# A change to a kernel

A Trainium2 kernel in raw Bass. Each change is traced through the code before it is run; then its result is given, and at the end why.

## The inputs

From the reference program:

~~~python
kernel_name = 'mk_adaln_ffn_d2_seqx_r8_7aae25'
~~~

The reference program's inputs, by name, type and shape:

~~~text
x: float32 [32, 32, 512]
condB_codebook: float32 [32]
itok_B_0_23: int32 [32]
L0_cond_weight: float32 [512, 512]
L0_cond_scale_log: float32 [512, 4, 1]
L0_cond_lora_A: float32 [64, 512]
L0_cond_lora_B: float32 [512, 64]
L0_ffn_weight_q4: int32 [8192, 16]
L0_ffn_weight_scale: float32 [8192, 1]
L0_ffn_bias: float32 [512]
L1_cond_W: float32 [512, 512]
L1_cond_b: float32 [512]
L1_cond_lora_As: float32 [32, 512, 16]
L1_cond_lora_Bs: float32 [32, 16, 512]
L1_ffn_W_gate: float16 [1792, 512]
L1_ffn_W_up: float16 [1792, 512]
L1_ffn_W_down: float16 [512, 1792]
~~~

## The kernel

This version passes the check below. Parts that the changes do not touch are left out, as marked.

~~~python
from contextlib import ExitStack
import concourse.bass as bass
from concourse import mybir
F32 = mybir.dt.float32
F32R = mybir.dt.float32r
F16 = mybir.dt.float16
BF16 = mybir.dt.bfloat16
I32 = mybir.dt.int32
ALU = mybir.AluOpType
ACT = mybir.ActivationFunctionType
AX_X = mybir.AxisListType.X
P = 128
T = 1024
D = 512
KT = D // P
NH = 2
N = T // NH
CODES = 32
CG = 4
RANK0 = 64
LORA0 = 32.0 / 64.0
GRP = 32
WARM_START = 4
WARM_MORE = 5
WARM_FILL = 3
TINY = 1e-8
R1 = 16
LORA1 = 32.0 / 16.0
SLOTS = 32
B = 32
TB = T // B
GB = P // R1
NG = B // GB
TG = GB * TB
M = 1792
MT = M // P
LAST_STORES = ((0, 0, 2), (0, 2, 2), (1, 0, 2), (1, 2, 1), (1, 3, 1))
HALVES = (slice(0, N // 2), slice(N // 2, N))
C_ID = 0
C_TRI = C_ID + P
C_IOTA = C_TRI + CODES
C_BM = C_IOTA + CODES
C_N = C_BM + TG
FIXED = 6
LOW, HIGH = slice(0, 2), slice(2, 4)
RING_LOW = ((0, LOW), (1, LOW), (0, HIGH), (1, HIGH), (0, LOW), (1, LOW))
RING_HIGH = ((0, LOW), (0, HIGH), (1, LOW), (1, HIGH), (0, HIGH), (1, LOW))
def build_program(nc, a, out):
    ctx = ExitStack()
    with ctx:
        def sb(name, shape, dt, stack=ctx):
            return stack.enter_context(nc.sbuf_tensor(name, shape, dt))
        def sem(name):
            return ctx.enter_context(nc.semaphore(name))
        con = sb("con", [P, C_N], F32)
        ones = sb("ones", [CODES, P], F32)
        codes_in = sb("codes_in", [1, CODES + 1], F32)
        half = sb("half", [P, CODES], F32)
        code = sb("code", [P, CODES], F32)
        peak = sb("peak", [P, 1], F32)
# ... lines 61 to 83 left out
        slot = sb("slot", [P, NG + 1], I32)
# ... lines 85 to 96 left out
        def zone(name, size, *uses):
            got = []
            for use in uses:
                with ExitStack() as part:
                    got.append([sb(n, s, d, part) for n, s, d in use])
            sb(name, [P, size], F32)
            return got
        (w2t_hi, w2t_lo), (bd_hi, bd_lo) = zone(
            "zone_w2t", 2 * KT * D,
            [("w2t_hi", [P, KT - 1, D], F32R), ("w2t_lo", [P, KT - 1, D], F32R)],
            [("bd_hi", [P, NG, D], F32R), ("bd_lo", [P, NG, D], F32R)])
        (above,), (w01_hi, w01_lo), (ad_hi, ad_lo) = zone(
            "zone_above", 2 * KT * D,
            [("above", [P, 2, KT, D], F32R)],
            [("w01_hi", [P, KT, D], F32R), ("w01_lo", [P, KT, D], F32R)],
            [("ad_hi", [P, KT, D], F32R), ("ad_lo", [P, KT, D], F32R)])
        (w0, q, w2t, dsb), (w01,), (wc_hi, wc_lo, wd_raw), (gu_w, d_w) = zone(
            "zone_l0", 4 * KT * D,
            [("w0", [P, KT, D], F32), ("q", [P, KT, D], F32), ("w2t", [P, KT, D], F32), ("dsb", [P, KT, D], F32)],
            [("w01", [P, KT, D], F32)],
            [("wc_hi", [P, KT, D], F32R), ("wc_lo", [P, KT, D], F32R), ("wd_raw", [P, MT, D], F16)],
            [("gu_w", [P, 2, 2, KT, P], F32R), ("d_w", [P, 2, D], F32R)])
        (lora, idle, _, q4, s2, lev), (x_hi, x_lo), (c_hi, c_lo) = zone(
            "zone_x", 2 * KT * T,
            [("lora", [P, 2 * D], F32), ("idle", [P, N], BF16),
             ("beside_x_hi", [P, KT * T - 2 * D - N // 2], F32),
             ("q4", [P, 2, D], I32), ("s2", [P, 2, D], F32), ("lev", [P, KT, D], I32)],
            [("x_hi", [P, KT, T], F32R), ("x_lo", [P, KT, T], F32R)],
            [("c_hi", [P, KT, T], F32R), ("c_lo", [P, KT, T], F32R)])
        ((w1_raw, ad_raw, bd_raw), (x1_hi, x1_lo), (h, h_hi, h_lo, gact)) = zone(
            "zone_x1", 2 * KT * T,
            [("w1_raw", [P, KT, D], F32), ("ad_raw", [P, B, KT * R1], F32), ("bd_raw", [P, NG, D], F32)],
            [("x1_hi", [P, KT, T], F32R), ("x1_lo", [P, KT, T], F32R)],
            [("h", [P, 2, N], F32), ("h_hi", [P, 2, N], F32R), ("h_lo", [P, 2, N], F32R),
             ("gact", [P, 2, N], F32)])
        bank = [ctx.enter_context(nc.psum_tensor(f"bank{i}", [P, N], F32)) for i in range(8)]
        acc, delta, wc = bank[0:4], bank[4:8], bank[4:8]
        codes_in_ready, con_in, slog_in, lora_in, q4_in, s2_in = (sem(n) for n in (
            "codes_in_ready", "con_in", "slog_in", "lora_in", "q4_in", "s2_in"))
        w0_in = [sem(f"w0_in{i}") for i in range(KT)]
        x_in = [sem(f"x_in{i}") for i in range(KT)]
        w1_in, slot_in, bias_in, gate_up_in, down_in = (sem(n) for n in (
            "w1_in", "slot_in", "bias_in", "gate_up_in", "down_in"))
        ad_in, ad_late_in, slots_in, mask_in = sem("ad_in"), sem("ad_late_in"), sem("slots_in"), sem("mask_in")
        bd_in = [sem(f"bd_in{i}") for i in range(NG)]
        stored = sem("stored")
        names = ("tiny", "ones_set", "idle_set", "codes_made", "code_read", "sum_done", "last_done", "scale_made",
                 "rscale_made", "base_made", "delta_made", "dsb_made", "q_sum", "q_made", "above_low", "above_high",
                 "diag_made", "diag_act", "diag_pool", "diag_first", "lora_padded", "low_used", "high_used", "place_made", "jump_made",
                 "levels", "w2t_made", "coded_made", "quant", "w01_hi_made", "w01_lo_made", "w2t_hi_made",
                 "w2t_lo_made", "row_made", "x_hi_made", "x_lo_made", "w1_hi_made", "w1_lo_made", "bd_hi_made",
                 "bd_lo_made", "ad_hi_made", "ad_lo_made", "wc_done", "wc_hi_made", "wc_lo_made", "x1_done",
                 "x1_made", "x1_hi_made", "x1_lo_made", "low_done", "ad_m_made", "ad_mhi_made", "ad_mlo_made",
                 "c_done", "c_hi_made", "c_lo_made", "gu_w_made", "d_w_made", "gate_done", "up_done",
                 "gact_made", "h_made", "h_hi_made", "h_lo_made", "down_done", "out_made", "jump_read",
                 "jump_hi_made", "jump_lo_made", "pairs_made")
        s = {n: sem(n) for n in names}
        block = ctx.enter_context(nc.Block())
        @block.sync
        def _(sp):
            sp.dma_start(codes_in[0:1, 0:CODES], a["codebook"]).then_inc(codes_in_ready, 16)
            sp.dma_start(lora[0:RANK0, :], a["lora"]).then_inc(lora_in, 16)
            for t in range(KT):
                sp.dma_start(w0[:, t, :], a["w0"][t]).then_inc(w0_in[t], 16)
            sp.dma_start(q4[:, :, :], a["q4"].rearrange("(w p) n -> p w n", p=P)).then_inc(q4_in, 16)
            for w in range(2):
                src = a["s2"][w * 8:(w + 1) * 8, :].unsqueeze(1).to_broadcast([8, 16, D])
                sp.dma_start(s2[:, w, :], src).then_inc(s2_in, 16)
            sp.dma_start(slots[:, :], a["slots"]).then_inc(slots_in, 16)
            for k in range(KT):
                sp.dma_start(x[:, k, :], a["x"][k * P:(k + 1) * P, :]).then_inc(x_in[k], 16)
            sp.dma_start(w1_raw[:, :, :], a["w1"].rearrange("(k p) n -> p k n", p=P)).then_inc(w1_in, 16)
            sp.dma_start(slot[:, :], a["slot"]).then_inc(slot_in, 16)
            sp.dma_start(con[:, C_BM:C_N], a["con"][:, C_BM:C_N]).then_inc(mask_in, 16)
            sp.dma_start(bias0[:, :], a["bias0"]).then_inc(bias_in, 16)
            sp.dma_start(bias1[:, :], a["bias1"]).then_inc(bias_in, 16)
            sp.wait_ge(slots_in, 16)
            for b in range(B // 2):
                slot_of = sp.value_load(slots[0:1, b:b + 1], min_val=0, max_val=SLOTS - 1)
                sp.dma_start(ad_raw[:, b, :], a["lora1_a"][bass.ds(slot_of, 1), :, :].rearrange("o p n -> (o p) n")
                             ).then_inc(ad_in, 16)
            sp.dma_start(wg_raw[:, :, :], a["wg"].rearrange("(k p) m -> p k m", p=P)).then_inc(gate_up_in, 16)
            sp.dma_start(wu_raw[:, :, :], a["wu"].rearrange("(k p) m -> p k m", p=P)).then_inc(gate_up_in, 16)
            sp.wait_ge(s["wc_done"], KT)
            sp.dma_start(wd_raw[:, :, :], a["wd"].rearrange("(t p) n -> p t n", p=P)).then_inc(down_in, 16)
            for m in range(KT):
                sp.wait_ge(s["out_made"], m + 1)
                sp.dma_start(out[m * P:(m + 1) * P, 0:N], x[:, m, 0:N]).then_inc(stored, 16)
            for i, m, count in LAST_STORES:
                sp.wait_ge(s["out_made"], KT + KT * i + m + count)
                at = slice(N + HALVES[i].start, N + HALVES[i].stop)
                sp.dma_start(out[m * P:(m + count) * P, at].rearrange("(m p) n -> p m n", p=P),
                             x[:, m:m + count, at]).then_inc(stored, 16)
            sp.wait_ge(stored, 16 * (KT + len(LAST_STORES)))
        @block.gpsimd
        def _(pool):
            pool.memset(lora[RANK0:P, :], 0.0).then_inc(s["lora_padded"], 1)
            pool.wait_ge(s["lora_padded"], 1)
            def fixed_part(e, i, src, col):
                pool.tensor_scalar(diag_fixed[:, e, i, :], con[:, C_ID:C_ID + P], src[:, col:col + 1], None, ALU.mult
                                   ).then_inc(s["diag_pool"], 1)
            pool.wait_ge(con_in, 16)
            pool.wait_ge(s["jump_read"], 1)
            fixed_part(2, 0, jump, CODES + 2)
            pool.wait_ge(s["jump_lo_made"], 1)
            fixed_part(2, 1, jump_lo, 2)
            fixed_part(3, 0, jump, CODES + 3)
            fixed_part(3, 1, jump_lo, 3)
            pool.wait_ge(slots_in, 16)
            for b in range(B // 2, B):
                slot_of = pool.value_load(slots[0:1, b:b + 1], min_val=0, max_val=SLOTS - 1)
                pool.dma_start(ad_raw[:, b, :], a["lora1_a"][bass.ds(slot_of, 1), :, :].rearrange("o p n -> (o p) n")
                               ).then_inc(ad_late_in, 16)
            pool.wait_ge(slot_in, 16)
            pool.tensor_scalar(row16[:, :], slot[:, 0:NG], float(R1), 0.0, ALU.mult, ALU.add).then_inc(s["row_made"], 1)
            pool.wait_ge(s["row_made"], 1)
            pool.tensor_tensor(row[:, :], row16[:, :], slot[:, NG:NG + 1].to_broadcast([P, NG]), ALU.add
                               ).then_inc(s["row_made"], 1)
            pool.wait_ge(s["row_made"], 2)
            for g in range(NG):
                pool.indirect_dma_start(bd_raw[:, g, :], None, a["lora1_b"],
                                        bass.IndirectOffsetOnAxis(ap=row[:, g:g + 1], axis=0)).then_inc(bd_in[g], 16)
        @block.scalar
        def _(act):
# ... lines 221 to 226 left out
            def diagonal_part(i, col, parity):
                src, at = (jump, col + CODES) if i == 0 else (jump_lo, col)
                act.activation(diag[:, parity, i, :], con[:, C_ID:C_ID + P], ACT.Copy,
                               scale=src[:, bass.ds(at, 1)]).then_inc(s["diag_made"], 1)
            def diagonal(e, col, parity):
                act.wait_ge(s["high_used"], e - 5)
                diagonal_part(0, col, parity)
                diagonal_part(1, col, parity)
            def fixed_part(e, i, src, col):
                act.activation(diag_fixed[:, e, i, :], con[:, C_ID:C_ID + P], ACT.Copy, scale=src[:, col:col + 1]
                               ).then_inc(s["diag_act"], 1)
            def lora_scaled(t):
                act.wait_ge(s["q_sum"], t + 1)
                act.activation(dsb[:, t, :], delta[t][:, :], ACT.Copy, scale=LORA0).then_inc(s["dsb_made"], 1)
            def by_scale(t):
                act.wait_ge(s["q_sum"], t + 1)
                for g in range(CG):
                    at = slice(g * P, (g + 1) * P)
                    ins = act.activation(q[:, t, at], q[:, t, at], ACT.Copy, scale=rscale[:, t * CG + g:t * CG + g + 1])
                ins.then_inc(s["q_made"], 1)
            act.wait_ge(con_in, 16)
            act.wait_ge(s["jump_made"], 1)
            act.activation(jump[:, :], bank[1][:, 0:2 * CODES], ACT.Copy).then_inc(s["jump_read"], 1)
            act.activation(jump_hi[:, :], bank[1][:, CODES:2 * CODES], ACT.Copy).then_inc(s["jump_hi_made"], 1)
            act.wait_ge(s["jump_read"], 1)
            fixed_part(1, 0, jump, CODES + 1)
# ... lines 253 to 269 left out
            def w2t_high(t):
                act.wait_ge(s["w2t_made"], t + 1)
                act.activation(w2t_hi[:, t - 1, :], w2t[:, t, :], ACT.Copy).then_inc(s["w2t_hi_made"], 1)
            def coded(t):
                if t < 2:
                    act.wait_ge(s["low_used"], 2 * more + 6)
                else:
                    act.wait_ge(s["high_used"], 2 * more + 8)
                for g in range(CG):
                    at, col = slice(g * P, (g + 1) * P), slice(t * CG + g, t * CG + g + 1)
                    ins = act.activation(w01[:, t, at], acc[t][:, at], ACT.Identity, bias=base0[:, col],
                                         scale=scale[:, col])
                ins.then_inc(s["coded_made"], 1)
            def w01_high(t):
                act.wait_ge(s["quant"], t + 1)
                act.activation(w01_hi[:, t, :], w01[:, t, :], ACT.Copy).then_inc(s["w01_hi_made"], 1)
            def x_high(n, k):
                act.wait_ge(x_in[k], 16)
                act.activation(x_hi[:, k, n * N:(n + 1) * N], x[:, k, n * N:(n + 1) * N], ACT.Copy
                               ).then_inc(s["x_hi_made"], 1)
            def w1_high(k):
                act.activation(w1_hi[:, k, :], w1_raw[:, k, :], ACT.Copy).then_inc(s["w1_hi_made"], 1)
            act.wait_ge(s["base_made"], 1)
            coded(0)
# ... lines 294 to 307 left out
            for k in range(KT):
                act.wait_ge(s["wc_done"], k + 1)
                act.wait_ge(s["w01_lo_made"], KT - 1)
                act.activation(wc_hi[:, k, :], wc[k][:, :], ACT.Copy, scale=2.0 / 15.0).then_inc(s["wc_hi_made"], 1)
            for k in range(KT):
                x_high(1, k)
            w1_high(2)
            w1_high(3)
            for k in range(KT):
# ... lines 317 to 319 left out
                act.activation(ad_hi[:, k, :].rearrange("p (b r) -> p b r", r=R1), ad_raw[:, :, k * R1:(k + 1) * R1],
                               ACT.Copy).then_inc(s["ad_hi_made"], 1)
            for g in range(NG):
                act.wait_ge(bd_in[g], 16)
                act.activation(bd_hi[:, g, :], bd_raw[:, g, :], ACT.Copy).then_inc(s["bd_hi_made"], 1)
            act.activation(spare[:, 1:2], ones[:, 0:1], ACT.Silu)
            act.wait_ge(s["w1_lo_made"], KT)
            act.wait_ge(s["ad_lo_made"], KT)
            act.wait_ge(s["bd_lo_made"], NG)
            def x1_high(i):
                n, m = i // KT, i % KT
                act.wait_ge(s["x1_made"], i + 1)
                act.activation(x1_hi[:, m, n * N:(n + 1) * N], x[:, m, n * N:(n + 1) * N], ACT.Copy
                               ).then_inc(s["x1_hi_made"], 1)
            def low_high(n):
                act.wait_ge(s["ad_m_made"], n + 1)
                if n:
                    act.wait_ge(s["c_done"], KT)
                act.activation(ad_mhi[:, :], ad_m[:, :], ACT.Copy).then_inc(s["ad_mhi_made"], 1)
            def c_high(i):
                n, m = i // KT, i % KT
                act.wait_ge(s["c_done"], i + 1)
                act.activation(c_hi[:, m, n * N:(n + 1) * N], bank[KT * n + m][:, :], ACT.Identity,
                               bias=bias1[:, m:m + 1]).then_inc(s["c_hi_made"], 1)
# ... lines 344 to 349 left out
            low_high(1)
            act.wait_ge(gate_up_in, 32)
            def gate_weights(u, parity, col, first=False):
                if not first:
                    act.wait_ge(s["gate_done"], u - 1)
                act.activation(gu_w[:, parity, 0, :, :], wg_raw[:, :, bass.ds(col, P)], ACT.Copy
                               ).then_inc(s["gu_w_made"], 1)
            def up_weights(u, parity, col, first=False):
                if not first:
                    act.wait_ge(s["up_done"], u - 1)
                act.activation(gu_w[:, parity, 1, :, :], wu_raw[:, :, bass.ds(col, P)], ACT.Copy
                               ).then_inc(s["gu_w_made"], 1)
            for u in range(2):
                gate_weights(u, u, u * P, True)
                up_weights(u, u, u * P, True)
            for m in range(KT, 2 * KT):
                c_high(m)
            def hidden_last(u, parity):
                act.wait_ge(s["h_made"], u - 1)
                act.wait_ge(s["down_done"], u - 1)
                for i, tok in enumerate(HALVES):
                    act.wait_ge(s["gate_done"], u + 1 + i)
                    act.activation(gact[:, parity, tok], bank[2 - 2 * i][:, tok], ACT.Silu
                                   ).then_inc(s["gact_made"], 1)
                    act.wait_ge(s["h_made"], u + 1 + i)
                    act.activation(h_hi[:, parity, tok], h[:, parity, tok], ACT.Copy).then_inc(s["h_hi_made"], 1)
            def hidden(u, col2, parity, more=True):
                act.wait_ge(s["gate_done"], u + 1)
                if not (isinstance(u, int) and u < 2):
                    act.wait_ge(s["h_made"], u - 1)
                act.activation(gact[:, parity, :], bank[2 * parity][:, :], ACT.Silu).then_inc(s["gact_made"], 1)
                if more:
                    gate_weights(u + 2, parity, col2)
                act.wait_ge(s["h_made"], u + 1)
                if not (isinstance(u, int) and u < 2):
                    act.wait_ge(s["down_done"], u - 1)
                act.activation(h_hi[:, parity, :], h[:, parity, :], ACT.Copy).then_inc(s["h_hi_made"], 1)
                if more:
                    up_weights(u + 2, parity, col2)
            act.wait_ge(s["c_done"], 2 * KT)
            for n in range(NH):
                base = n * MT
                hidden(base, 2 * P, 0)
                hidden(base + 1, 3 * P, 1)
                with act.Fori(1, MT // 2 - 1) as i:
                    hidden(base + 2 * i, i * (2 * P) + 2 * P, 0)
                    hidden(base + 2 * i + 1, i * (2 * P) + 3 * P, 1)
                hidden(base + MT - 2, 0, 0, n == 0)
                if n == 0:
                    hidden(base + MT - 1, P, 1)
# ... lines 400 to 402 left out
        def _(dve):
            steps = [0]
            def mark(ins):
                steps[0] += 1
                ins.then_inc(s["tiny"], 1)
                return steps[0]
            def after(number):
                dve.wait_ge(s["tiny"], number)
            def link(ins):
                after(mark(ins))
# ... lines 413 to 423 left out
            half_made = mark(dve.tensor_scalar(half[:, :], codes, rpeak[:, 0:1], 0.5, ALU.mult, ALU.mult))
            dve.tensor_scalar(code[:, :], codes, rpeak[:, 0:1], None, ALU.mult).then_inc(s["code_read"], 1)
            after(half_made)
            bound_made = mark(dve.tensor_tensor(bound[:, 1:CODES], half[:, 0:CODES - 1], half[:, 1:CODES], ALU.add))
# ... lines 428 to 448 left out
            def diagonal_sum(col, i, src, mask):
                return dve.scalar_tensor_tensor(out=pick[:, i, :], in0=src[0:CODES, :], scalar=1.0,
                                                in1=con[0:CODES, mask:mask + CODES], op0=ALU.mult, op1=ALU.mult,
                                                accum_out=col[:, :])
# ... lines 453 to 466 left out
            dve.tensor_scalar(place[:, CODES:2 * CODES], iota, rank[:, 0:1], step_c[:, 0:1], ALU.is_equal,
                              ALU.mult).then_inc(s["place_made"], 1)
            after(count_made)
            dve.tensor_scalar(njump[:, :], peak[:, :], -5.0, 2.0, ALU.add, ALU.max).then_inc(s["pairs_made"], 1)
            def add_lora(t):
                dve.wait_ge(w0_in[t], 16)
                dve.wait_ge(s["delta_made"], t + 1)
                return dve.scalar_tensor_tensor(out=q[:, t, :], in0=delta[t][:, :], scalar=LORA0, in1=w0[:, t, :],
                                                op0=ALU.mult, op1=ALU.add).then_inc(s["q_sum"], 1)
            def first_part(i, src, col):
                dve.tensor_scalar(diag_fixed[:, 0, i, :], con[:, C_ID:C_ID + P], src[:, col:col + 1], None, ALU.mult
                                  ).then_inc(s["diag_first"], 1)
            def levels(high):
                w = lev[:, high:KT:2, :]
                if high:
                    dve.tensor_scalar(w, q4[:, :, :], 4, 15, ALU.logical_shift_right, ALU.bitwise_and
                                      ).then_inc(s["levels"], 1)
                else:
                    dve.tensor_scalar(w, q4[:, :, :], 15, None, ALU.bitwise_and).then_inc(s["levels"], 1)
            def compare_low(e):
                parity, place_of = RING_LOW[e]
                if e >= 4:
                    dve.wait_ge(s["low_used"], e - 3)
                dve.tensor_scalar(above[:, parity, place_of, :], q[:, LOW, :], jump[:, e:e + 1], None, ALU.is_gt
                                  ).then_inc(s["above_low"], 1)
            def compare_high(e):
                parity, place_of = RING_HIGH[e]
                if e in (0, 2):
                    dve.wait_ge(s["low_used"], 2 * more + (5 + e // 2))
                elif e in (1, 3):
                    dve.wait_ge(s["high_used"], 2 * more + (1 + e // 2))
                else:
                    dve.wait_ge(s["high_used"], 2 * more + e)
                dve.tensor_scalar(above[:, parity, place_of, :], q[:, HIGH, :], jump[:, e:e + 1], None, ALU.is_gt
                                  ).then_inc(s["above_high"], 1)
            def compare(e, col, parity):
                dve.wait_ge(s["low_used"], e - 1)
                dve.tensor_scalar(above[:, parity, LOW, :], q[:, LOW, :], jump[:, bass.ds(col, 1)], None,
                                  ALU.is_gt).then_inc(s["above_low"], 1)
                dve.wait_ge(s["high_used"], e - 5)
                dve.wait_ge(s["q_made"], 2)
                dve.tensor_scalar(above[:, parity, HIGH, :], q[:, HIGH, :], jump[:, bass.ds(col, 1)], None,
                                  ALU.is_gt).then_inc(s["above_high"], 1)
# ... lines 510 to 528 left out
            def dequantised(t):
                dve.scalar_tensor_tensor(out=w2t[:, t, :], in0=lev[:, t, :], scalar=-7.5, in1=s2[:, t // 2, :],
                                         op0=ALU.add, op1=ALU.mult).then_inc(s["w2t_made"], 1)
            def w2t_low(t):
                dve.wait_ge(s["w2t_hi_made"], t)
                dve.tensor_tensor(w2t_lo[:, t - 1, :], w2t[:, t, :], w2t_hi[:, t - 1, :].bitcast(F32), ALU.subtract
                                  ).then_inc(s["w2t_lo_made"], 1)
# ... lines 536 to 546 left out
            def w01_low(t):
                dve.wait_ge(s["w01_hi_made"], t)
                dve.tensor_tensor(w01_lo[:, t, :], w01[:, t, :], w01_hi[:, t, :].bitcast(F32), ALU.subtract
                                  ).then_inc(s["w01_lo_made"], 1)
            def with_lora(t):
                dve.wait_ge(s["coded_made"], t + 1)
                dve.wait_ge(s["dsb_made"], t + 1)
                dve.tensor_tensor(w01[:, t, :], w01[:, t, :], dsb[:, t, :], ALU.add).then_inc(s["quant"], 1)
            def x_low(n, k):
                at = slice(n * N, (n + 1) * N)
                dve.wait_ge(s["x_hi_made"], n * KT + k + 1)
                dve.tensor_tensor(x_lo[:, k, at], x[:, k, at], x_hi[:, k, at].bitcast(F32), ALU.subtract
                                  ).then_inc(s["x_lo_made"], 1)
# ... lines 560 to 610 left out
            def x1_sum(i):
                n, m = i // KT, i % KT
                at = x[:, m, n * N:(n + 1) * N]
                dve.wait_ge(s["x1_done"], i + 1)
                dve.scalar_tensor_tensor(out=at, in0=bank[KT * n + m][:, :], scalar=bias0[:, m:m + 1], in1=at,
                                         op0=ALU.add, op1=ALU.add).then_inc(s["x1_made"], 1)
            def x1_low(i):
                n, m = i // KT, i % KT
                dve.wait_ge(s["x1_hi_made"], i + 1)
                dve.tensor_tensor(x1_lo[:, m, n * N:(n + 1) * N], x[:, m, n * N:(n + 1) * N],
                                  x1_hi[:, m, n * N:(n + 1) * N].bitcast(F32), ALU.subtract).then_inc(s["x1_lo_made"], 1)
            def low_mask(n):
                dve.wait_ge(mask_in, 16)
                dve.wait_ge(s["low_done"], n + 1)
                if n:
                    dve.wait_ge(s["ad_mlo_made"], 1)
                mask = con[:, C_BM:C_BM + TG].unsqueeze(1).to_broadcast([P, 2, TG])
                dve.tensor_tensor(ad_m[:, :].rearrange("p (g t) -> p g t", g=2),
                                  bank[KT * n + 3][:, :].rearrange("p (g t) -> p g t", g=2), mask, ALU.mult
                                  ).then_inc(s["ad_m_made"], 1)
                dve.wait_ge(s["ad_mhi_made"], n + 1)
                dve.tensor_tensor(ad_mlo[:, :], ad_m[:, :], ad_mhi[:, :].bitcast(F32), ALU.subtract
                                  ).then_inc(s["ad_mlo_made"], 1)
            def c_low(i):
                n, m = i // KT, i % KT
                dve.wait_ge(s["c_hi_made"], i + 1)
                dve.scalar_tensor_tensor(out=c_lo[:, m, n * N:(n + 1) * N], in0=bank[KT * n + m][:, :],
                                         scalar=bias1[:, m:m + 1], in1=c_hi[:, m, n * N:(n + 1) * N].bitcast(F32),
                                         op0=ALU.add, op1=ALU.subtract).then_inc(s["c_lo_made"], 1)
            dve.wait_ge(bias_in, 32)
            for n in range(NH):
# ... lines 642 to 649 left out
            low_mask(1)
            def down_weights(u, parity, t):
                if not (isinstance(u, int) and u < 2):
                    dve.wait_ge(s["down_done"], u - 1)
                dve.tensor_copy(d_w[:, parity, :].unsqueeze(1), wd_raw[:, bass.ds(t, 1), :]).then_inc(s["d_w_made"], 1)
            for m in range(KT, 2 * KT):
                c_low(m)
            dve.wait_ge(down_in, 16)
            dve.wait_ge(s["c_done"], 2 * KT)
            def hidden(u, t, parity):
                dve.wait_ge(s["gact_made"], u + 1)
                dve.wait_ge(s["up_done"], u + 1)
                if not (isinstance(u, int) and u < 2):
                    dve.wait_ge(s["h_lo_made"], u - 1)
                dve.tensor_tensor(h[:, parity, :], gact[:, parity, :], bank[2 * parity + 1][:, :], ALU.mult
                                  ).then_inc(s["h_made"], 1)
                down_weights(u, parity, t)
                dve.wait_ge(s["h_hi_made"], u + 1)
                dve.tensor_tensor(h_lo[:, parity, :], h[:, parity, :], h_hi[:, parity, :].bitcast(F32), ALU.subtract
                                  ).then_inc(s["h_lo_made"], 1)
            def hidden_last(u, t, parity):
                dve.wait_ge(s["h_lo_made"], u - 1)
                down_weights(u, parity, t)
                for i, tok in enumerate(HALVES):
                    dve.wait_ge(s["gact_made"], u + 1 + i)
                    dve.wait_ge(s["up_done"], u + 1 + i)
                    dve.tensor_tensor(h[:, parity, tok], gact[:, parity, tok], bank[3 - 2 * i][:, tok], ALU.mult
                                      ).then_inc(s["h_made"], 1)
                    dve.wait_ge(s["h_hi_made"], u + 1 + i)
                    dve.tensor_tensor(h_lo[:, parity, tok], h[:, parity, tok], h_hi[:, parity, tok].bitcast(F32),
                                      ALU.subtract).then_inc(s["h_lo_made"], 1)
            def out_sum_last():
                for i, tok in enumerate(HALVES):
                    for m in range(KT):
                        at = x[:, m, N + tok.start:N + tok.stop]
                        dve.wait_ge(s["last_done"], KT * i + m + 1)
                        dve.tensor_tensor(at, bank[KT + m][:, tok], at, ALU.add).then_inc(s["out_made"], 1)
            def out_sum(n):
                for m in range(KT):
                    at = x[:, m, n * N:(n + 1) * N]
                    if m < KT - 1:
                        dve.wait_ge(s["sum_done"], (KT - 1) * n + m + 1)
                    else:
                        dve.wait_ge(s["down_done"], (n + 1) * MT)
                    dve.tensor_tensor(at, bank[KT + m][:, :], at, ALU.add).then_inc(s["out_made"], 1)
            for n in range(NH):
                base = n * MT
                hidden(base, 0, 0)
                if n:
                    out_sum(n - 1)
                hidden(base + 1, 1, 1)
                with dve.Fori(1, MT // 2 - n) as i:
                    hidden(base + 2 * i, 2 * i, 0)
                    hidden(base + 2 * i + 1, 2 * i + 1, 1)
                if n:
                    hidden(base + MT - 2, MT - 2, 0)
                    hidden_last(base + MT - 1, MT - 1, 1)
            out_sum_last()
        @block.tensor
        def _(pe):
            def keep_warm(count):
                for _ in range(count):
                    pe.matmul(bank[0][:, :], idle[:, 0:P], idle[:, :], start=True, stop=True)
# ... lines 713 to 719 left out
            def lora_product(t):
                pe.matmul(delta[t][:, :], lora[:, D + t * P:D + (t + 1) * P], lora[:, 0:D], start=True, stop=True
                          ).then_inc(s["delta_made"], 1)
# ... lines 723 to 736 left out
            def add_fixed(e, tiles, ring, used):
                for part in range(2):
                    if e == 0:
                        pe.wait_ge(s["diag_first"], part + 1)
                    elif e in (2, 3):
                        pe.wait_ge(s["diag_pool"], 2 * (e - 2) + part + 1)
                    else:
                        pe.wait_ge(s["diag_act"], 2 * max(e - 3, 0) + part + 1)
                    parity, place_of = ring[e]
                    for i, t in enumerate(tiles):
                        mm = pe.matmul(acc[t][:, :], diag_fixed[:, e, part, :], above[:, parity, place_of.start + i, :],
                                       start=(t < 2 and e == 0 and part == 0), stop=False, skip_group_check=True)
                mm.then_inc(s[used], 1)
            def add_half(tiles, parity, used):
                for t in tiles:
                    for part in range(2):
                        mm = pe.matmul(acc[t][:, :], diag[:, parity, part, :], above[:, parity, t, :],
                                       start=False, stop=False, skip_group_check=True)
                mm.then_inc(s[used], 1)
            def add_jump(e, parity):
                pe.wait_ge(s["diag_made"], 2 * e - 10)
                pe.wait_ge(s["above_low"], e + 1)
                add_half((0, 1), parity, "low_used")
                pe.wait_ge(s["above_high"], e - 5)
                add_half((2, 3), parity, "high_used")
# ... lines 762 to 774 left out
            def three(dst, w_hi, w_lo, v_hi, v_lo, start, stop):
                pe.matmul(dst, w_hi, v_hi, start=start, stop=False)
                pe.matmul(dst, w_hi, v_lo, start=False, stop=False)
                return pe.matmul(dst, w_lo, v_hi, start=False, stop=stop)
            for t in range(KT):
# ... lines 780 to 786 left out
                for k in range(KT):
# ... lines 788 to 793 left out
                    if t == KT - 1:
                        mm.then_inc(s["wc_done"], 1)
            for k in range(KT):
                pe.wait_ge(s["wc_hi_made"], k + 1)
                pe.wait_ge(s["wc_lo_made"], k + 1)
                pe.wait_ge(s["x_lo_made"], k + 1)
                for m in range(KT):
                    mm = three(bank[m][:, :], wc_hi[:, k, m * P:(m + 1) * P], wc_lo[:, k, m * P:(m + 1) * P],
                               x_hi[:, k, 0:N], x_lo[:, k, 0:N], k == 0, k == KT - 1)
                    if k == KT - 1:
                        mm.then_inc(s["x1_done"], 1)
            for m in range(KT):
                for k in range(KT):
                    pe.wait_ge(s["x_lo_made"], KT + k + 1)
                    mm = three(bank[KT + m][:, :], wc_hi[:, k, m * P:(m + 1) * P], wc_lo[:, k, m * P:(m + 1) * P],
                               x_hi[:, k, N:T], x_lo[:, k, N:T], k == 0, k == KT - 1)
                mm.then_inc(s["x1_done"], 1)
            for n in range(NH):
                pe.wait_ge(s["x1_lo_made"], (n + 1) * KT)
                for gg in range(2):
                    g = 2 * n + gg
                    for k in range(KT):
                        mm = three(bank[KT * n + 3][:, gg * TG:(gg + 1) * TG], ad_hi[:, k, g * P:(g + 1) * P],
                                   ad_lo[:, k, g * P:(g + 1) * P], x1_hi[:, k, g * TG:(g + 1) * TG],
                                   x1_lo[:, k, g * TG:(g + 1) * TG], k == 0, k == KT - 1)
                mm.then_inc(s["low_done"], 1)
                for m in range(KT):
                    if m == KT - 1:
                        pe.wait_ge(s["ad_m_made"], n + 1)
                    for k in range(KT):
                        three(bank[KT * n + m][:, :], w1_hi[:, k, m * P:(m + 1) * P], w1_lo[:, k, m * P:(m + 1) * P],
                              x1_hi[:, k, n * N:(n + 1) * N], x1_lo[:, k, n * N:(n + 1) * N], k == 0, False)
                    pe.wait_ge(s["ad_mlo_made"], n + 1)
                    for gg in range(2):
                        g = 2 * n + gg
                        mm = three(bank[KT * n + m][:, gg * TG:(gg + 1) * TG], bd_hi[:, g, m * P:(m + 1) * P],
                                   bd_lo[:, g, m * P:(m + 1) * P], ad_mhi[:, gg * TG:(gg + 1) * TG],
                                   ad_mlo[:, gg * TG:(gg + 1) * TG], False, gg == 1)
                    mm.then_inc(s["c_done"], 1)
            def gate_up(u, parity, n):
                tok = slice(n * N, (n + 1) * N)
                for part in range(2):
                    pe.wait_ge(s["gu_w_made"], 2 * u + part + 1)
                    if not (isinstance(u, int) and u < 2):
                        if part == 0:
                            pe.wait_ge(s["h_made"], u - 1)
                    for k in range(KT):
                        w = gu_w[:, parity, part, k, :]
                        pe.matmul(bank[2 * parity + part][:, :], w, c_hi[:, k, tok], start=(k == 0), stop=False)
                        mm = pe.matmul(bank[2 * parity + part][:, :], w, c_lo[:, k, tok], start=False,
                                       stop=(k == KT - 1))
                    mm.then_inc(s["up_done" if part else "gate_done"], 1)
            def gate_up_last(u, parity, n):
                for i, tok in enumerate(HALVES):
                    at = slice(n * N + tok.start, n * N + tok.stop)
                    for part in range(2):
                        pe.wait_ge(s["gu_w_made"], 2 * u + part + 1)
                        pe.wait_ge(s["h_made"], u - 1 + i)
                        for k in range(KT):
                            w = gu_w[:, parity, part, k, :]
                            pe.matmul(bank[2 - 2 * i + part][:, tok], w, c_hi[:, k, at], start=(k == 0), stop=False)
                            mm = pe.matmul(bank[2 - 2 * i + part][:, tok], w, c_lo[:, k, at], start=False,
                                           stop=(k == KT - 1))
                        mm.then_inc(s["up_done" if part else "gate_done"], 1)
            def down_last(u):
                pe.wait_ge(s["d_w_made"], u + 1)
                for i, tok in enumerate(HALVES):
                    pe.wait_ge(s["h_hi_made"], u + 1 + i)
                    pe.wait_ge(s["h_lo_made"], u + 1 + i)
                    for m in range(KT):
                        if i:
                            pe.wait_ge(s["out_made"], KT + m + 1)
                        for parity in range(2):
                            w = d_w[:, parity, m * P:(m + 1) * P]
                            pe.matmul(bank[KT + m][:, tok], w, h_hi[:, parity, tok], start=False, stop=False,
                                      skip_group_check=True)
                            mm = pe.matmul(bank[KT + m][:, tok], w, h_lo[:, parity, tok], start=False,
                                           stop=(parity == 1), skip_group_check=True)
                        mm.then_inc(s["last_done"], 1)
            def down(u, parity, first=False, last=False):
                pe.wait_ge(s["d_w_made"], u + 1)
                pe.wait_ge(s["h_hi_made"], u + 1)
                pe.wait_ge(s["h_lo_made"], u + 1)
                for m in range(KT):
                    w = d_w[:, parity, m * P:(m + 1) * P]
                    pe.matmul(bank[KT + m][:, :], w, h_hi[:, parity, :], start=first, stop=False,
                              skip_group_check=True)
                    mm = pe.matmul(bank[KT + m][:, :], w, h_lo[:, parity, :], start=False, stop=last,
                                   skip_group_check=True)
                    if last and m < KT - 1:
                        mm.then_inc(s["sum_done"], 1)
                mm.then_inc(s["down_done"], 1)
            for n in range(NH):
                base = n * MT
                if n == 0:
                    pe.wait_ge(s["c_lo_made"], KT)
                    gate_up(0, 0, 0)
                gate_up(base + 1, 1, n)
                if n:
                    pe.wait_ge(s["out_made"], KT)
                else:
                    pe.wait_ge(s["c_lo_made"], 2 * KT)
                down(base, 0, first=True)
                with pe.Fori(1, MT // 2 - n) as i:
                    gate_up(base + 2 * i, 0, n)
                    down(base + 2 * i - 1, 1)
                    gate_up(base + 2 * i + 1, 1, n)
                    down(base + 2 * i, 0)
                if n == 0:
                    gate_up(base + MT, 0, n + 1)
                    down(base + MT - 1, 1, last=True)
                else:
                    gate_up(base + MT - 2, 0, n)
                    down(base + MT - 3, 1)
                    gate_up_last(base + MT - 1, 1, n)
                    down_last(base + MT - 1)
def host_constants(np):
    con = np.zeros((P, C_N), np.float32)
    con[:, C_ID:C_ID + P] = np.eye(P)
    rows, toks = np.arange(P)[:, None], np.arange(TG)[None, :]
    con[:, C_BM:C_BM + TG] = np.where(rows // R1 == toks // TB, LORA1, 0.0)
    con[:CODES, C_TRI:C_TRI + CODES] = np.tril(np.ones((CODES, CODES)))
    con[:, C_IOTA:C_IOTA + CODES] = np.arange(1, CODES + 1)
    return con
def kernel(**inputs):
    import numpy as np
    import concourse.bacc as bacc
    from concourse import mybir as mb
    from concourse.bass_utils import run_bass_kernel_spmd as run
    v = {k: np.asarray(x) for k, x in inputs.items()}
    arrays = {
        "codebook": v["condB_codebook"].reshape(1, CODES),
        "slog": v["L0_cond_scale_log"].reshape(2, P, 2, CG).transpose(1, 0, 2, 3).reshape(P, KT * CG),
# ... lines 927 to 929 left out
        "w0": v["L0_cond_weight"].reshape(2, P, 2, D).transpose(0, 2, 1, 3).reshape(KT, P, D),
        "slot": np.concatenate([np.repeat(v["itok_B_0_23"], R1).reshape(NG, P).T,
                                (np.arange(P, dtype=np.int32) % R1)[:, None]], axis=1),
        "q4": v["L0_ffn_weight_q4"].reshape(D, D // 2).T,
# ... lines 934 to 947 left out
    aps = {k: nc.dram_tensor("in_" + k, x.shape, mb.dt.from_np(x.dtype), kind="ExternalInput").ap()
           for k, x in arrays.items()}
    out = nc.dram_tensor("out_t", (D, T), mb.dt.float32, kind="ExternalOutput").ap()
# ... lines 951 to 954 left out
~~~

## The check

Each version is built for the chip and then run in the instruction-level simulator with its race detector on. The run must end, and the outputs must be finite and agree with the reference within bounds. A version can fail by a data race, a semaphore race, a deadlock, NaN or inf, wrong values, a read of memory that it has not written, or a refusal by the build. The simulator fills memory that was never written with NaN and refuses most reads of bytes that still belong to an earlier tile.

## Change 1, to the kernel above

~~~diff
--- before.py
+++ after.py
@@ -34,8 +34,7 @@
 TG = GB * TB
 M = 1792
 MT = M // P
-LAST_STORES = ((0, 0, 2), (0, 2, 2), (1, 0, 2), (1, 2, 1), (1, 3, 1))
-HALVES = (slice(0, N // 2), slice(N // 2, N))
+LAST_SLOT = 2
 C_ID = 0
 C_TRI = C_ID + P
 C_IOTA = C_TRI + CODES
@@ -115,7 +114,7 @@
             [("w0", [P, KT, D], F32), ("q", [P, KT, D], F32), ("w2t", [P, KT, D], F32), ("dsb", [P, KT, D], F32)],
             [("w01", [P, KT, D], F32)],
             [("wc_hi", [P, KT, D], F32R), ("wc_lo", [P, KT, D], F32R), ("wd_raw", [P, MT, D], F16)],
-            [("gu_w", [P, 2, 2, KT, P], F32R), ("d_w", [P, 2, D], F32R)])
+            [("gu_w", [P, 2, 2, KT, P], F32R), ("d_w", [P, 3, D], F32R)])
         (lora, idle, _, q4, s2, lev), (x_hi, x_lo), (c_hi, c_lo) = zone(
             "zone_x", 2 * KT * T,
             [("lora", [P, 2 * D], F32), ("idle", [P, N], BF16),
@@ -127,7 +126,7 @@
             "zone_x1", 2 * KT * T,
             [("w1_raw", [P, KT, D], F32), ("ad_raw", [P, B, KT * R1], F32), ("bd_raw", [P, NG, D], F32)],
             [("x1_hi", [P, KT, T], F32R), ("x1_lo", [P, KT, T], F32R)],
-            [("h", [P, 2, N], F32), ("h_hi", [P, 2, N], F32R), ("h_lo", [P, 2, N], F32R),
+            [("h", [P, 2, N], F32), ("h_hi", [P, 3, N], F32R), ("h_lo", [P, 3, N], F32R),
              ("gact", [P, 2, N], F32)])
         bank = [ctx.enter_context(nc.psum_tensor(f"bank{i}", [P, N], F32)) for i in range(8)]
         acc, delta, wc = bank[0:4], bank[4:8], bank[4:8]
@@ -182,12 +181,10 @@
             for m in range(KT):
                 sp.wait_ge(s["out_made"], m + 1)
                 sp.dma_start(out[m * P:(m + 1) * P, 0:N], x[:, m, 0:N]).then_inc(stored, 16)
-            for i, m, count in LAST_STORES:
-                sp.wait_ge(s["out_made"], KT + KT * i + m + count)
-                at = slice(N + HALVES[i].start, N + HALVES[i].stop)
-                sp.dma_start(out[m * P:(m + count) * P, at].rearrange("(m p) n -> p m n", p=P),
-                             x[:, m:m + count, at]).then_inc(stored, 16)
-            sp.wait_ge(stored, 16 * (KT + len(LAST_STORES)))
+            for m in range(KT):
+                sp.wait_ge(s["out_made"], KT + m + 1)
+                sp.dma_start(out[m * P:(m + 1) * P, N:T], x[:, m, N:T]).then_inc(stored, 16)
+            sp.wait_ge(stored, 16 * 2 * KT)
         @block.gpsimd
         def _(pool):
             pool.memset(lora[RANK0:P, :], 0.0).then_inc(s["lora_padded"], 1)
@@ -365,14 +362,11 @@
             for m in range(KT, 2 * KT):
                 c_high(m)
             def hidden_last(u, parity):
+                act.wait_ge(s["gate_done"], u + 1)
                 act.wait_ge(s["h_made"], u - 1)
-                act.wait_ge(s["down_done"], u - 1)
-                for i, tok in enumerate(HALVES):
-                    act.wait_ge(s["gate_done"], u + 1 + i)
-                    act.activation(gact[:, parity, tok], bank[2 - 2 * i][:, tok], ACT.Silu
-                                   ).then_inc(s["gact_made"], 1)
-                    act.wait_ge(s["h_made"], u + 1 + i)
-                    act.activation(h_hi[:, parity, tok], h[:, parity, tok], ACT.Copy).then_inc(s["h_hi_made"], 1)
+                act.activation(gact[:, parity, :], bank[2 * parity][:, :], ACT.Silu).then_inc(s["gact_made"], 1)
+                act.wait_ge(s["h_made"], u + 1)
+                act.activation(h_hi[:, LAST_SLOT, :], h[:, parity, :], ACT.Copy).then_inc(s["h_hi_made"], 1)
             def hidden(u, col2, parity, more=True):
                 act.wait_ge(s["gate_done"], u + 1)
                 if not (isinstance(u, int) and u < 2):
@@ -668,22 +662,19 @@
                 dve.tensor_tensor(h_lo[:, parity, :], h[:, parity, :], h_hi[:, parity, :].bitcast(F32), ALU.subtract
                                   ).then_inc(s["h_lo_made"], 1)
             def hidden_last(u, t, parity):
+                dve.tensor_copy(d_w[:, LAST_SLOT, :].unsqueeze(1), wd_raw[:, bass.ds(t, 1), :]).then_inc(s["d_w_made"], 1)
+                dve.wait_ge(s["gact_made"], u + 1)
+                dve.wait_ge(s["up_done"], u + 1)
                 dve.wait_ge(s["h_lo_made"], u - 1)
-                down_weights(u, parity, t)
-                for i, tok in enumerate(HALVES):
-                    dve.wait_ge(s["gact_made"], u + 1 + i)
-                    dve.wait_ge(s["up_done"], u + 1 + i)
-                    dve.tensor_tensor(h[:, parity, tok], gact[:, parity, tok], bank[3 - 2 * i][:, tok], ALU.mult
-                                      ).then_inc(s["h_made"], 1)
-                    dve.wait_ge(s["h_hi_made"], u + 1 + i)
-                    dve.tensor_tensor(h_lo[:, parity, tok], h[:, parity, tok], h_hi[:, parity, tok].bitcast(F32),
-                                      ALU.subtract).then_inc(s["h_lo_made"], 1)
+                dve.tensor_tensor(h[:, parity, :], gact[:, parity, :], bank[2 * parity + 1][:, :], ALU.mult
+                                  ).then_inc(s["h_made"], 1)
+                dve.wait_ge(s["h_hi_made"], u + 1)
+                dve.tensor_tensor(h_lo[:, LAST_SLOT, :], h[:, parity, :], h_hi[:, LAST_SLOT, :].bitcast(F32), ALU.subtract
+                                  ).then_inc(s["h_lo_made"], 1)
             def out_sum_last():
-                for i, tok in enumerate(HALVES):
-                    for m in range(KT):
-                        at = x[:, m, N + tok.start:N + tok.stop]
-                        dve.wait_ge(s["last_done"], KT * i + m + 1)
-                        dve.tensor_tensor(at, bank[KT + m][:, tok], at, ALU.add).then_inc(s["out_made"], 1)
+                for m in range(KT):
+                    dve.wait_ge(s["last_done"], m + 1)
+                    dve.tensor_tensor(x[:, m, N:T], bank[KT + m][:, :], x[:, m, N:T], ALU.add).then_inc(s["out_made"], 1)
             def out_sum(n):
                 for m in range(KT):
                     at = x[:, m, n * N:(n + 1) * N]
@@ -843,33 +834,23 @@
                         mm = pe.matmul(bank[2 * parity + part][:, :], w, c_lo[:, k, tok], start=False,
                                        stop=(k == KT - 1))
                     mm.then_inc(s["up_done" if part else "gate_done"], 1)
-            def gate_up_last(u, parity, n):
-                for i, tok in enumerate(HALVES):
-                    at = slice(n * N + tok.start, n * N + tok.stop)
-                    for part in range(2):
-                        pe.wait_ge(s["gu_w_made"], 2 * u + part + 1)
-                        pe.wait_ge(s["h_made"], u - 1 + i)
-                        for k in range(KT):
-                            w = gu_w[:, parity, part, k, :]
-                            pe.matmul(bank[2 - 2 * i + part][:, tok], w, c_hi[:, k, at], start=(k == 0), stop=False)
-                            mm = pe.matmul(bank[2 - 2 * i + part][:, tok], w, c_lo[:, k, at], start=False,
-                                           stop=(k == KT - 1))
-                        mm.then_inc(s["up_done" if part else "gate_done"], 1)
+            def down_part(m, slot):
+                w = d_w[:, slot, m * P:(m + 1) * P]
+                pe.matmul(bank[KT + m][:, :], w, h_hi[:, slot, :], start=False, stop=False, skip_group_check=True)
+                return pe.matmul(bank[KT + m][:, :], w, h_lo[:, slot, :], start=False, stop=(slot == LAST_SLOT),
+                                 skip_group_check=True)
             def down_last(u):
-                pe.wait_ge(s["d_w_made"], u + 1)
-                for i, tok in enumerate(HALVES):
-                    pe.wait_ge(s["h_hi_made"], u + 1 + i)
-                    pe.wait_ge(s["h_lo_made"], u + 1 + i)
-                    for m in range(KT):
-                        if i:
-                            pe.wait_ge(s["out_made"], KT + m + 1)
-                        for parity in range(2):
-                            w = d_w[:, parity, m * P:(m + 1) * P]
-                            pe.matmul(bank[KT + m][:, tok], w, h_hi[:, parity, tok], start=False, stop=False,
-                                      skip_group_check=True)
-                            mm = pe.matmul(bank[KT + m][:, tok], w, h_lo[:, parity, tok], start=False,
-                                           stop=(parity == 1), skip_group_check=True)
-                        mm.then_inc(s["last_done"], 1)
+                for number in (u, u + 1):
+                    pe.wait_ge(s["d_w_made"], number)
+                    pe.wait_ge(s["h_hi_made"], number)
+                    pe.wait_ge(s["h_lo_made"], number)
+                    if number == u:
+                        down_part(0, 0)
+                        down_part(1, 0)
+                for m in range(KT):
+                    if m >= 2:
+                        down_part(m, 0)
+                    down_part(m, LAST_SLOT).then_inc(s["last_done"], 1)
             def down(u, parity, first=False, last=False):
                 pe.wait_ge(s["d_w_made"], u + 1)
                 pe.wait_ge(s["h_hi_made"], u + 1)
@@ -904,8 +885,8 @@
                     down(base + MT - 1, 1, last=True)
                 else:
                     gate_up(base + MT - 2, 0, n)
+                    gate_up(base + MT - 1, 1, n)
                     down(base + MT - 3, 1)
-                    gate_up_last(base + MT - 1, 1, n)
                     down_last(base + MT - 1)
 def host_constants(np):
     con = np.zeros((P, C_N), np.float32)
~~~

### Trace

1. The diff, hunk by hunk.
   - Constants: `LAST_STORES` and `HALVES` go; `LAST_SLOT = 2` arrives.
   - `zone_l0`: `d_w` grows from 2 to 3 slots.
   - `zone_x1`: `h_hi` and `h_lo` grow from 2 to 3 slots, so `h_lo` and `gact` move.
   - Sync: the last five half stores become four full stores on `out_made`; the final wait on `stored` changes.
   - Scalar `hidden_last`: one pass, `h_hi` into slot 2, no `down_done` wait.
   - Vector `hidden_last`: `d_w` and `h_lo` into slot 2, one pass; `out_sum_last` covers whole banks 4 to 7.
   - Tensor: `gate_up_last` goes; `down_part` and a new `down_last` come in; `gate_up(base + MT - 1, 1, n)` moves ahead of `down(base + MT - 3, 1)`.

2. Does the larger `d_w` collide with `wd_raw`, which is live? In fp32 words per partition, `wc_hi` is 0..2048, `wc_lo` 2048..4096, and `wd_raw` starts at 4096 (14*512 halves, 3584 words, ending at 7680). `gu_w` takes 2*2*4*128 = 2048 words and `d_w` 1536, so `d_w` ends at 3584. No overlap. Slot 2 is 3072..3584, which was `wc_lo`, read by the x1 matmuls. The vector queue passes `dve.wait_ge(s["c_done"], 2 * KT)` before any `hidden`, and the tensor engine increments that after the x1 matmuls. The Trainium skill's TensorE page says matmuls start and end in program order, so those reads are over.

3. `zone_x1`: `h` 0..1024, `h_hi` 1024..2560, `h_lo` 2560..4096, `gact` 4096..5120, within 8192. `gact` now lies on the start of `x1_lo` (4096..8192), written by the vector engine and read by the tensor engine. Could the scalar engine write `gact` too early? Its `act.wait_ge(s["c_done"], 2 * KT)` precedes the first `hidden`, and the last `c_done` follows every read of `x1_lo`, which followed `x1_lo_made`. The same wait, on the vector side, covers `h` and `h_lo` over `x1_hi`. Closed.

4. The tensor queue near the end, with `base` = 14 and `MT` = 14. `pe.Fori(1, MT // 2 - n)` runs i = 1..5; the trip i = 1 is gate_up(16), down(15), gate_up(17), down(16); i = 5 is gate_up(24), down(23), gate_up(25), down(24). Then gate_up(26), gate_up(27), down(25), down_last(27). Can gate_up(27) wait for something that needs down(25)?
   - It waits for `gu_w_made` 55 and 56, and `h_made` 26.
   - Weights 27 come from scalar hidden(25): gate part after `gate_done` 26, then `h_made` 26, `down_done` 24, then `up_done` 26. `down_done` 24 is given by down(23), already ahead.
   - `h_made` 26 is vector hidden(25): `gact_made` 26, `up_done` 26, `h_lo_made` 24. Its `down_weights(25)` then waits for `down_done` 24.
   Nothing there needs down(25). No cycle.

5. Bank reuse by gate_up(27): parity 1, banks 2 and 3. Their last readers are unit 25's Silu and product. `pe.wait_ge(s["h_made"], u - 1)` is 26 and means h(25) is made, which itself followed `gact_made` 26. Both readers have finished, so no bank conflict.

6. Unit 26 on scalar and vector. Scalar hidden(26) waits for `gate_done` 27, `h_made` 25, later `h_made` 27 and `down_done` 25; down(24) gives 25 and stands before gate_up(26). Vector hidden(26) waits for `gact_made` 27, `up_done` 27, `h_lo_made` 25, `down_done` 25, `h_hi_made` 27. All reachable. Slot 0 of `h_hi`, `h_lo`, `d_w` was last read by down(24), covered by 25.

7. Unit 27, where `down_done` 26 is no longer awaited. Does that expose slot 1 to an overwrite while down(25) reads it? The last unit writes `h_hi`, `h_lo` and `d_w` only at `LAST_SLOT`, so slot 1 of those three stays. `h[:, 1]` is rewritten; its readers are the copy and subtraction of unit 25, covered by `dve.wait_ge(s["h_lo_made"], u - 1)` = 26. `gact[:, 1]` is rewritten after `h_made` 26, that is after h(25) read it. The scalar call of `hidden_last` falls in left-out lines; its signature did not change.
   Same-engine visibility: `h_lo` reads `h` after `h_hi_made` 28, which the scalar engine gives only after `h_made` 28. A semaphore chain therefore separates the two vector instructions.

8. Does `down_last` take the right counts? With u = 27 the loop takes 27 then 28. Count 27 of `d_w_made`, `h_hi_made` and `h_lo_made` means unit 26 in slot 0; 28 means unit 27 in slot 2. Each single producer raises its count in order, so no other increment can meet these waits. Contributions: m = 0 and 1 get slot 0 early, then slot 2; m = 2 and 3 get slot 0 then slot 2. Every bank 4..7 receives units 26 and 27 exactly once, with `start=False` keeping the sums. down(25) supplies unit 25 from slot 1. Values are complete; only the fp32 order matches or nearly matches the old one.

9. The tensor wait on `out_made` in the old `down_last` vanished. Is a bank still written after a sum reads it? `last_done` m+1 is attached to the final matmul of bank 4+m, and no later matmul names that bank. While the vector engine reads bank 4, the tensor engine writes 5, 6, 7. The PSUM page of the Trainium skill makes an increment on the matmul itself a completion signal, so reading after it is ordered.

10. Stores. `out_made` reaches 4 from the first half, 8 at the end. Store m waits for 4+m+1 and reads `x[:, m, N:T]`, written by exactly that sum. Eight stores give 128, and `16 * 2 * KT` is 128. Each output row block and column half is covered once.

11. Legality: slot 2 of `d_w`, `h_hi`, `h_lo` is F32R, written by the same kinds of instruction as the other slots. Each matmul output is 512 fp32 columns, one bank. Printed uses of `HALVES` and `LAST_STORES` are all removed.

12. Weighing: no fault found. The riskiest new access is the unguarded write of `d_w[:, LAST_SLOT, :]` while down(25) may run; it is closed by the separate slot and by `dve.wait_ge(s["c_done"], 2 * KT)` for the old bytes. The moved gate_up(27) is closed by `h_made` 26. The forecast is that the version passes.

Verdict before the run: it passes the check (chance of passing: 95 in 100).

### Result

The version passed the check. It also gave the right result on a Trainium2 chip.

## Why change 1 passed

A near version failed with a data race:

~~~text
PsumBankConflict: PSUM bank conflict (core 0): DVE READ(bank7) and the earlier PE WRITE(bank7) both use PSUM bank 7, partitions 0-31, and nothing orders them: the earlier instruction is PE instruction #1086 and engine DVE is only synchronized with PE instructions through #1084.
Prior Instruction I-2349 :  PE Matmult out=[dt.float32@bank7_set+256:[[512, 128], [1, 256]]] in=[dt.float32r@h_lo_set+1280:[[1536, 128], [1, 256]], dt.float32r@d_w_set+1408:[[1536, 128], [1, 128]]] start_tensor_calc=False stop_tensor_calc=True tile_size=(128, 128) tile_position=(0, 0)  update:S[last_done]++1
[cut]
~~~

From that version to this one (the hunks that bear on the fault; 2 others are left out):

~~~diff
--- before.py
+++ after.py
@@ -678,11 +673,7 @@
                                   ).then_inc(s["h_lo_made"], 1)
             def out_sum_last():
-                for m in range(KT - 1):
+                for m in range(KT):
                     dve.wait_ge(s["last_done"], m + 1)
                     dve.tensor_tensor(x[:, m, N:T], bank[KT + m][:, :], x[:, m, N:T], ALU.add).then_inc(s["out_made"], 1)
-                for i, half in enumerate(HALVES):
-                    at = x[:, KT - 1, N + half.start:N + half.stop]
-                    dve.wait_ge(s["last_done"], KT + i)
-                    dve.tensor_tensor(at, bank[2 * KT - 1][:, half], at, ALU.add).then_inc(s["out_made"], 1)
             def out_sum(n):
                 for m in range(KT):
@@ -844,11 +835,10 @@
                                        stop=(k == KT - 1))
                     mm.then_inc(s["up_done" if part else "gate_done"], 1)
-            def down_part(m, slot, at):
+            def down_part(m, slot):
                 w = d_w[:, slot, m * P:(m + 1) * P]
-                pe.matmul(bank[KT + m][:, at], w, h_hi[:, slot, at], start=False, stop=False, skip_group_check=True)
-                return pe.matmul(bank[KT + m][:, at], w, h_lo[:, slot, at], start=False, stop=(slot == LAST_SLOT),
+                pe.matmul(bank[KT + m][:, :], w, h_hi[:, slot, :], start=False, stop=False, skip_group_check=True)
+                return pe.matmul(bank[KT + m][:, :], w, h_lo[:, slot, :], start=False, stop=(slot == LAST_SLOT),
                                  skip_group_check=True)
             def down_last(u):
-                whole = slice(0, N)
                 for number in (u, u + 1):
                     pe.wait_ge(s["d_w_made"], number)
@@ -856,11 +846,10 @@
                     pe.wait_ge(s["h_lo_made"], number)
                     if number == u:
-                        down_part(0, 0, whole)
-                        down_part(1, 0, whole)
+                        down_part(0, 0)
+                        down_part(1, 0)
                 for m in range(KT):
                     if m >= 2:
-                        down_part(m, 0, whole)
-                    for part in (HALVES if m == KT - 1 else (whole,)):
-                        down_part(m, LAST_SLOT, part).then_inc(s["last_done"], 1)
+                        down_part(m, 0)
+                    down_part(m, LAST_SLOT).then_inc(s["last_done"], 1)
             def down(u, parity, first=False, last=False):
                 pe.wait_ge(s["d_w_made"], u + 1)
~~~

The easiest place to break is the last reduction: the tensor engine fills banks 4 to 7 while the vector engine drains them. `down_part(m, LAST_SLOT).then_inc(s["last_done"], 1)` marks a bank only after its final matmul, and `dve.wait_ge(s["last_done"], m + 1)` holds the whole-bank read for it. Later matmuls name other banks.

The near version split bank 7 into `HALVES`, each half raising `last_done`. Its vector loop read the first half after `dve.wait_ge(s["last_done"], KT + i)`, count 4, while the tensor engine still owed the second. The message shows this: PE #1086 writes `bank7_set+256`, with `h_lo` offset 1280 (slot 2, second half) and `d_w` offset 1408 (slot 2, m = 3); DVE is synchronized only through #1084. That #1084 closes the first half is likely, from the issue order.

The columns are disjoint, yet the bank and partitions are shared. The rule comes from the message ("both use PSUM bank 7, partitions 0-31") and from the Trainium skill's PSUM page, which guards by bank and quadrant, not address. That page says a real overlap raises a hardware error; the near version on a chip: not run.

Moving `gate_up(base + MT - 1, 1, n)` forward stays safe through its wait for `h_made` 26.

The trace in hindsight. The forecast was right. Step 9 decided it: `last_done` sits on the final matmul of each bank and nothing later writes that bank, which is the ordering the near version broke. Recounted: the waits of unit 27 (`gu_w_made` 55 and 56, `h_made` 26), `d_w` ending at word 3584 below `wd_raw` at 4096, `gact` at 4096, and 128 for `stored`. Step 12 names the `d_w` slot as riskiest; the near run points to the drain of bank 7 instead. Step 7 rested on the left-out scalar call of `hidden_last`; the pass settles that doubt for the checker, as it does the deadlock question of step 4.

To carry over. When the last matmuls into a PSUM bank are split or merged by columns, check that the increment a reader waits for follows the final write to the whole bank on those partitions, not only the write to the columns read, or that the later matmuls into that bank wait for the read, as the old `down_last` did through `out_made`.
